# A change to a kernel

A Trainium2 kernel in raw Bass. Each change is traced through the code before it is run; then its result is given, and at the end why.

## The inputs

The reference program's inputs, by name, type and shape:

~~~text
x: float32 [4, 512, 512]
ctx_512: float32 [4, 512, 128]
mask_SxS2_bk1: bool [512, 512]
mask_BxS2_bf0: bool [4, 512]
L0_xattn_Wq: float32 [128, 128]
L0_xattn_bq: float32 [128]
L0_xattn_Wk: float32 [128, 128]
L0_xattn_bk: float32 [128]
L0_ffn_router_w: float32 [512, 8]
L0_ffn_gate_up_w: float32 [8, 512, 512]
L0_ffn_down_w: float32 [8, 256, 512]
L0_ffn_shared_gate_w: float32 [512, 256]
L0_ffn_shared_up_w: float32 [512, 256]
L0_ffn_shared_down_w: float32 [256, 512]
~~~

## The kernel

This version passes the check below. Parts that the changes do not touch are left out, as marked.

~~~python
import numpy as np
import concourse.bass as bass
from concourse import mybir
from contextlib import ExitStack
P = 128
B, S, D, H = 4, 512, 512, 128
T = B * S
TILES = T // P
RT = S // P
KC = D // P
E, K, I = 8, 2, 256
IC = I // P
SHARED = 0
CH = 2
ROUTED = (K * T + E * (P - 1)) // P
JOBS = TILES + ROUTED
EPS = 1e-5
SCALING = float(H) ** -0.5
BIG = 3e38
MASKED = -1e30
SCRATCH = 2048
XS = 4
X2S = 6
TS = 3
LAG = 2
AHEAD = 2
ROW = D + E
CHUNKS = 3 * (E + 1)
EARLY = 3 * (E - 1)
NC = K * TILES
BOUNDS = (0, 2, 3, 5, 7, 9, 11, 13, 14, 15, 16, 17, 18, 19, 20, 21, 21)
BIAS = 8
CAREFUL = 8
READY = EARLY + 1
LAST = CHUNKS - 3
PARTS = ((0, 8), (8, 16), (16, 24), (24, 28), (28, NC))
FIRST = TILES - LAG
def build(nc, x, ctx, mask, kpad, wq, bq, wk, bk, router_w, gate_up_w, down_w, sg_w, su_w, sd_w, out):
    f32r = mybir.dt.float32r
    f32, bf16, f16, i32, u8 = mybir.dt.float32, mybir.dt.bfloat16, mybir.dt.float16, mybir.dt.int32, mybir.dt.uint8
    ALU, ACT, X = mybir.AluOpType, mybir.ActivationFunctionType, mybir.AxisListType.X
    x_t = x.rearrange("b (r p) d -> (b r) p d", p=P)
    out_t = out.rearrange("(t p) d -> t p d", p=P)
    xn_dram = nc.dram_tensor("xn_rows", (T, ROW), f32, kind="Internal").ap()
    xn_t = xn_dram.rearrange("(t p) d -> t p d", p=P)
    stack = ExitStack()
    with stack:
        def sem(name):
            return stack.enter_context(nc.semaphore(name))
        def sems(name, n=XS):
            return [sem(f"{name}{i}") for i in range(n)]
        top_of = [(nc.sbuf_base + 31) // 32 * 32]
        size = {f32: 4, f32r: 4, bf16: 2, f16: 2, i32: 4, u8: 1}
        def at(offset, name, shape, dt=f32):
            return nc.alloc_sbuf_tensor_at(name, shape, dt, offset=offset, align_bytes=32)
        def new(name, shape, dt=f32):
            offset = top_of[0]
            top_of[0] = (offset + int(np.prod(shape[1:])) * size[dt] + 31) // 32 * 32
            assert top_of[0] <= nc.sbuf_usable_end
            return at(offset, name, shape, dt)
        def here():
            return top_of[0]
        gu_hi_at = here()
        gu_hi = new("gu_hi", [P, E + 1, KC, 2 * I], f32r)
        dn_hi_at = here()
        dn_hi = new("dn_hi", [P, E + 1, IC, D], f32r)
        gu_lo_at = here()
        gu_lo = new("gu_lo", [P, E + 1, KC, 2 * I], bf16)
        dn_lo_at = here()
        dn_lo = new("dn_lo", [P, E + 1, IC, D], bf16)
        ctx_in = at(gu_hi_at + 6 * 8192, "ctx_in", [P, TILES, H])
        qkT = at(gu_hi_at + 7 * 8192, "qkT", [P, 2 * T])
        ctxT = at(dn_hi_at + 6 * 4096, "ctxT", [P, 2, S])
        mask_pen = at(dn_hi_at + 7 * 4096, "mask_pen", [P, RT, S], bf16)
        kpad_pen = at(dn_hi_at + 8 * 4096, "kpad_pen", [P, B, S], bf16)
        mask_in = at(gu_lo_at + 6 * 4096, "mask_in", [P, RT, S], u8)
        kpad_in = at(gu_lo_at + 6 * 4096 + 2048, "kpad_in", [P, B, S], u8)
        xn = at(gu_lo_at + 7 * 4096, "xn", [P, XS, D])
        wqk = at(dn_lo_at + 6 * 2048, "wqk", [P, 2, H])
        wqkT = at(dn_lo_at + 6 * 2048 + 1024, "wqkT", [P, 2, H])
        pen = at(dn_lo_at + 7 * 2048, "pen", [P, XS, S], bf16)
        pen1 = at(gu_lo_at + 6 * 4096, "pen1", [P, RT, S], bf16)
        x_hi_at = here()
        x_hi = new("x_hi", [P, TS, KC, P], f32r)
        x_lo_at = here()
        x_lo = new("x_lo", [P, TS, KC, P], f32r)
        x_bf_at = here()
        x_bf = new("x_bf", [P, TS, KC, P], bf16)
        h = new("h", [P, 2, I])
        h_hi = new("h_hi", [P, 2, IC, P], f32r)
        h_lo = new("h_lo", [P, 2, IC, P], f32r)
        h_bf = new("h_bf", [P, 2, IC, P], bf16)
        stage = new("stage", [P, 3, CH, D])
        x2_at = here()
        x2 = new("x2", [P, X2S, D])
        xin_at = here()
        xin = new("xin", [P, XS, D])
        new("xg_end", [P, XS * E])
        y = at(x2_at, "y", [P, XS, D])
        xg = at(xin_at, "xg", [P, XS, ROW])
        arena = [x2_at + XS * D * 4]
        def old(name, shape, dt=f32):
            offset = arena[0]
            arena[0] = (offset + int(np.prod(shape[1:])) * size[dt] + 31) // 32 * 32
            assert arena[0] <= xin_at + XS * D * 4
            return at(offset, name, shape, dt)
        oh = old("oh", [P, K, TILES * E])
        eq_at = arena[0]
        eq = old("eq", [P, TILES, E])
        lgs = old("lgs", [P, TILES, E])
        both = at(eq_at, "both", [P, K, TILES * E])
        both2_at = arena[0]
        both2 = old("both2", [P, K, TILES * E])
        hole = at(both2_at, "hole", [P, ROUTED])
        as_large = at(both2_at, "as_large", [P, 2, E, E])
        place = old("place", [P, TILES, E])
        other = at(arena[0], "other", [P, XS - 1, ROUTED])
        larger = at(arena[0], "larger", [P, 2, E, E])
        cmp = old("cmp", [P, E, TILES])
        ecmp = at(x2_at + XS * D * 4, "ecmp", [P, ROUTED, E], bf16)
        G = old("G", [P, ROUTED, NC], f16)
        R = old("R", [P, ROUTED, NC], f16)
        OB = [at(gu_hi_at + 8 * 8192 + 2 * P * first, f"OB{first}", [P, P, end - first], f16) for first, end in PARTS]
        rows_wide = at(x_hi_at + 2048, "rows_wide", [P, P, NC // 4], f16)
        jobs_wide = at(dn_hi_at + 8 * 4096, "jobs_wide", [P, ROUTED, NC], f16)
        ident = new("ident", [P, P])
        ones = new("ones", [P, P], bf16)
# ... lines 128 to 139 left out
        efl = new("efl", [P, ROUTED])
        ohs = at(x_bf_at + 1024, "ohs", [P, (TILES + 2) * E], bf16)
        p8 = at(x_bf_at + 1024 + 288, "p8", [P, TILES, E])
        top = new("top", [P, K, TILES])
        best = new("best", [P, TILES])
# ... lines 145 to 171 left out
        spent = new("spent", [P, 1])
        zeros = at(x2_at + (X2S - 1) * D * 4, "zeros", [P, D])
        qT = qkT[:, 0:T]
        kT = qkT[:, T:2 * T]
        bank = [stack.enter_context(nc.psum_tensor(f"bank{i}", [P, 512], f32)) for i in range(8)]
# ... lines 177 to 184 left out
        def ps_g(n):
            return bank[0] if n >= TILES - 1 and n % 2 else bank[4]
        def ps_y(n):
            return bank[1] if n >= FIRST - 1 and n % 2 else bank[6]
        def pen_of(t):
            return pen1[:, t % RT, :] if t // RT == 1 else pen[:, t % XS, :]
        def ps_hT(n):
            return bank[7] if n == TILES - 1 else bank[5]
        def rows_T(n):
            src = ps_xT[n % 2 if n >= TILES else 0]
            return src[:].rearrange("p (k t) -> p k t", k=KC)
        ld_w, ld_b, ld_ctx0, ld_ctx1, ld_ctx, ld_mask, ld_rw = (
            sem("ld_w"), sem("ld_b"), sem("ld_ctx0"), sem("ld_ctx1"), sem("ld_ctx"), sem("ld_mask"), sem("ld_rw"))
        ld_x, ld_st, st_xn, st_y = sems("ld_x"), sems("ld_st", 3), sems("st_xn"), sems("st_y", X2S)
        gt_xg, add_y = sems("gt_xg"), sems("add_y")
        st_trash, st_p8 = sem("st_trash"), sem("st_p8")
        c_ident, c_half, c_table, zero_s = sem("c_ident"), sem("c_half"), sem("c_table"), sem("zero_s")
        hi_s, lo_s, lolast_s, rwhi_s, rwlo_s = sem("hi_s"), sem("lo_s"), sem("lolast_s"), sem("rwhi_s"), sem("rwlo_s")
        bq_ready, wT_ps, wT_ready, ctxT_ps, ctxT_ready, proj_ps, proj_ready = (
            sem("bq_ready"), sem("wT_ps"), sem("wT_ready"), sem("ctxT_ps"), sem("ctxT_ready"), sem("proj_ps"),
            sem("proj_ready"))
        pen_ready, pens_s, pen_s = sem("pen_ready"), sem("pens_s"), sem("pen_s")
        score_ps, raw_s, max_s, nbias_s, exp_s, rinv_s, x2_s = (
            sem("score_ps"), sem("raw_s"), sem("max_s"), sem("nbias_s"), sem("exp_s"), sem("rinv_s"), sem("x2_s"))
        bn1_s, bn2_s, mv1_s, mv2_s, ve_s, rstd_s, nrstd_s, nmr_s, xn_s = (
            sem("bn1_s"), sem("bn2_s"), sem("mv1_s"), sem("mv2_s"), sem("ve_s"), sem("rstd_s"), sem("nrstd_s"), sem("nmr_s"), sem("xn_s"))
        xT_ps, xhi_s, xbf_s, xlo_s, logit_ps = (
            sem("xT_ps"), sem("xhi_s"), sem("xbf_s"), sem("xlo_s"), sem("logit_ps"))
        g_ps, act_s, sm_s, h_s, hT_ps, hhi_s, hbf_s, hlo_s, y_ps, y_s = (
            sem("g_ps"), sem("act_s"), sem("sm_s"), sem("h_s"), sem("hT_ps"), sem("hhi_s"), sem("hbf_s"), sem("hlo_s"),
            sem("y_ps"), sem("y_s"))
        lgs_s, pexp_s, p8_s, oh_s, ohs_s, rank_ps, G_s, R_s, OB_s, map_ps, wide_s, expert_s, row_s, table_s, scatter_s, need_s = (
            sem("lgs_s"), sem("pexp_s"), sem("p8_s"), sem("oh_s"), sem("ohs_s"), sem("rank_ps"), sem("G_s"), sem("R_s"),
            sem("OB_s"), sem("map_ps"), sem("wide_s"), sem("expert_s"), sem("row_s"), sem("table_s"), sem("scatter_s"), sem("need_s"))
        pool_step, dve_step, ylast_s = sem("pool_step"), sem("dve_step"), sem("ylast_s")
        block = stack.enter_context(nc.Block())
        gu_src = gate_up_w.rearrange("e (k p) f -> e p k f", p=P)
        dn_src = down_w.rearrange("e (k p) d -> e p k d", p=P)
        def third(pair, c):
            place, i = c // 3, c % 3
            return pair[0][:, place, CH * i:CH * (i + 1), :] if i < 2 else pair[1][:, place]
        def chunks(s):
            return range(BOUNDS[s], BOUNDS[s + 1])
        def stored_xn(t):
            return 16 * (t // XS + 1)
        def stored_y(t):
            return 16 * (t // X2S + 1)
        @block.sync
        def _(sp):
            ctx_rows = ctx.rearrange("b (r p) h -> p (b r) h", p=P)
            sp.dma_start(wqk[:, 0, :], wq).then_inc(ld_w, 16)
            sp.dma_start(wqk[:, 1, :], wk).then_inc(ld_w, 16)
            sp.dma_start(ctx_in[:, 0:RT], ctx_rows[:, 0:RT]).then_inc(ld_ctx0, 16)
            for t in range(AHEAD):
                sp.dma_start(xin[:, t, :], x_t[t]).then_inc(ld_x[t], 16)
            for i in range(2):
                for half, w in enumerate((sg_w, su_w)):
                    sp.dma_start(stage[:, i, :, half * I:(half + 1) * I],
                                 w.rearrange("(k p) f -> p k f", p=P)[:, CH * i:CH * (i + 1), :]).then_inc(ld_st[i], 16)
            sp.dma_start(ctx_in[:, RT:2 * RT], ctx_rows[:, RT:2 * RT]).then_inc(ld_ctx1, 16)
            for t in range(AHEAD, XS):
                sp.dma_start(xin[:, t, :], x_t[t]).then_inc(ld_x[t], 16)
            sp.dma_start(rw[:], router_w.rearrange("(k p) e -> p k e", p=P)).then_inc(ld_rw, 16)
            sp.dma_start(stage[:, 2], sd_w.rearrange("(k p) d -> p k d", p=P)).then_inc(ld_st[2], 16)
            sp.dma_start(ctx_in[:, 2 * RT:], ctx_rows[:, 2 * RT:]).then_inc(ld_ctx, 16)
            def weights(c):
                expert, i = c // 3 - 1, c % 3
                sp.wait_ge(lo_s, c - 2)
                src = gu_src[expert, :, CH * i:CH * (i + 1), :] if i < 2 else dn_src[expert]
                sp.dma_start(stage[:, i], src).then_inc(ld_st[i], 16)
            def x_load(t):
                sp.wait_ge(x2_s, t - XS + 1)
                sp.dma_start(xin[:, t % XS, :], x_t[t]).then_inc(ld_x[t % XS], 16)
            def xn_store(t):
                sp.wait_ge(xn_s, t + 1)
                sp.dma_start(xn_t[t][:, 0:D], xn[:, t % XS, :]).then_inc(st_xn[t % XS], 16)
            def y_store(t):
                sp.wait_ge(y_s, t + 1)
                sp.dma_start(out_t[t], x2[:, t % X2S, :]).then_inc(st_y[t % X2S], 16)
            for s in range(TILES):
                if s + XS < TILES:
                    x_load(s + XS)
                for c in chunks(s)[0:1]:
                    weights(c + 3)
                if 0 <= s - LAG - 1 < TILES - LAG - 2:
                    y_store(s - LAG - 1)
                for c in chunks(s)[1:]:
                    weights(c + 3)
                xn_store(s)
# ... lines 274 to 281 left out
        def _(pool):
            steps = [0]
            def then(ins):
                steps[0] += 1
                ins.then_inc(pool_step, 1)
                pool.wait_ge(pool_step, steps[0])
            g = nc.gpsimd
            def iota(dst, pattern, base_, mult):
                return g.iota(dst, pattern=pattern, base=base_, channel_multiplier=mult,
                              allow_small_or_imprecise_dtypes=True)
            then(g.memset(ident[:], 0.0))
# ... lines 293 to 305 left out
            g.memset(ones[:], 1.0)
            g.memset(below[:], 1.0)
            then(g.memset(triangle[:], 1.0))
            g.affine_select(out=below[:], in_=below[:], compare_op=ALU.is_gt, fill=0.0, base=0,
                            pattern=[[1, E], [-1, E]], channel_multiplier=0)
            g.affine_select(out=triangle[:], in_=triangle[:], compare_op=ALU.is_gt, fill=0.0, base=0,
                            pattern=[[1, P]], channel_multiplier=-1).then_inc(c_table, 1)
            def inv_std(r, first, end, number):
                g.tensor_scalar(ve[:, r, first:end], mv[:, r, first:end, 1], EPS, None, ALU.add).then_inc(ve_s, 1)
                pool.wait_ge(ve_s, number)
                g.tensor_tensor(rstd[:, r, first:end], ve[:, r, first:end], mhalf[:, first:end], ALU.pow).then_inc(rstd_s, 1)
            def negated_std(t):
                r = (t - AHEAD) % XS
                g.tensor_scalar(nrstd[:, r:r + 1], rstd[:, r, 1:2], -1.0, None, ALU.mult).then_inc(nrstd_s, 1)
            def first_inv_std(t):
                pool.wait_ge(mv1_s, t + 1)
                inv_std((t - AHEAD) % XS, 1, 2, t + 1)
            def pair_inv_std(s):
                if s + AHEAD < TILES:
                    pool.wait_ge(mv1_s, s + AHEAD + 1)
                pool.wait_ge(mv2_s, s + 1)
                inv_std(s % XS, 0, 2 if s + AHEAD < TILES else 1, s + AHEAD + 1)
                pool.wait_ge(rstd_s, s + AHEAD + 1)
                if s < TILES - 1:
                    g.tensor_scalar(nmr[:, s % XS:s % XS + 1], mv[:, s % XS, 0, 0:1], rstd[:, s % XS, 0:1], -1.0,
                                    ALU.mult, ALU.mult).then_inc(nmr_s, 1)
                if BIAS <= s + AHEAD < TILES:
                    negated_std(s + AHEAD)
            def penalty(t):
                pool.wait_ge(max_s, t - XS + 1)
                g.tensor_tensor(pen[:, t % XS, :], mask_pen[:, t % RT, :], kpad_pen[:, t // RT, :],
                                ALU.add).then_inc(pen_s, 1)
            def low_part(c):
                pool.wait_ge(hi_s, c + 1)
                g.tensor_tensor(third((gu_lo, dn_lo), c), stage[:, c % 3], third((gu_hi, dn_hi), c).bitcast(f32),
                                ALU.subtract).then_inc(lo_s, 1)
            first_inv_std(0)
            low_part(0)
            first_inv_std(1)
            def clear_spare_rows():
                g.memset(zeros[:], 0.0).then_inc(zero_s, 1)
                pool.wait_ge(zero_s, 1)
                g.dma_start(out_t[TILES:TILES + XS].rearrange("r p d -> p r d"),
                            zeros[:].unsqueeze(1).to_broadcast([P, XS, D])).then_inc(st_trash, 16)
            def late_low(c):
                if c % 3 < 2:
                    t = TILES - XS + c % 3
                    pool.wait_ge(st_xn[t % XS], stored_xn(t))
                    pool.wait_ge(xT_ps, t + 1)
                else:
                    pool.wait_ge(max_s, TILES)
                low_part(c)
            for s in range(TILES):
                if s == TILES - 1:
                    late_low(EARLY)
                if s == 0:
                    pair_inv_std(s)
                    pool.wait_ge(pens_s, 2)
                    low_part(1)
                    clear_spare_rows()
                elif s == 1:
                    pair_inv_std(s)
                    pool.wait_ge(rwhi_s, 1)
                    g.tensor_tensor(rw_lo[:], rw[:], rw_hi[:].bitcast(f32), ALU.subtract).then_inc(rwlo_s, 1)
                    low_part(2)
                else:
                    if s + 2 in range(2 * RT, TILES):
                        penalty(s + 2)
                    for c in chunks(s)[0:1]:
                        low_part(c)
                    pair_inv_std(s)
                    for c in chunks(s)[1:]:
                        low_part(c)
            pool.wait_ge(pexp_s, TILES)
            g.tensor_scalar(p8[:], pexp[:], BIG, 1.0, ALU.min, ALU.add).then_inc(p8_s, 1)
            def gather(n):
                r = n % XS
                if n < TILES + XS:
                    pool.wait_ge(table_s, 1)
                else:
                    pool.wait_ge(h_s, n - XS + 1)
                g.indirect_dma_start(
                    out=xg[:, r, :], out_offset=None, in_=xn_dram,
                    in_offset=bass.IndirectOffsetOnAxis(ap=jgather[:, n - TILES:n - TILES + 1], axis=0),
                    bounds_check=T - 1).then_inc(gt_xg[r], 16)
            def needed(n, d):
                return pool.value_load(jneed[0:1, d - 1, n - TILES:n - TILES + 1], min_val=16,
                                       max_val=16 * (ROUTED // XS + 1))
            def scatter(n):
                r, turn = n % XS, (n - TILES) // XS
                first = n < TILES + 2 * XS - 1
                if n == TILES + 2 * XS - 1:
                    pool.wait_ge(need_s, XS - 1)
                need = [] if first else [needed(n, d) for d in range(1, XS)]
                pool.wait_ge(y_s, n + 1)
                if n == JOBS - 1:
                    pool.wait_ge(ylast_s, 1)
                for d in range(1, XS):
                    if not first:
                        pool.wait_ge(add_y[(n - d) % XS], need[d - 1])
                    elif n - d >= TILES:
                        pool.wait_ge(add_y[(n - d) % XS], 16 * ((n - d - TILES) // XS + 1))
                g.indirect_dma_start(
                    out=out, out_offset=bass.IndirectOffsetOnAxis(ap=jscatter[:, n - TILES:n - TILES + 1], axis=0),
                    in_=y[:, r, :], in_offset=None, bounds_check=T + XS * P - 1, compute_op=ALU.add).then_inc(add_y[r], 16)
            for t in range(TILES - XS, TILES):
                pool.wait_ge(st_xn[t % XS], stored_xn(t))
# ... lines 413 to 429 left out
        def _(act):
            a = nc.scalar
            act.dma_start(bqk[:, 0:1], bq.rearrange("(p o) -> p o", o=1)).then_inc(ld_b, 16)
            act.dma_start(bqk[:, 1:2], bk.rearrange("(p o) -> p o", o=1)).then_inc(ld_b, 16)
            act.dma_start(mask_in[:], mask.rearrange("(r p) s -> p r s", p=P)).then_inc(ld_mask, 16)
            act.dma_start(kpad_in[:].rearrange("p b s -> p (b s)"),
                          kpad.rearrange("b s -> (b s)").partition_broadcast(P)).then_inc(ld_mask, 16)
            def ctx_copy(b):
                act.wait_ge(ctxT_ps, b + 1)
                if b >= 2:
                    act.wait_ge(proj_ps, 2 * (b - 1))
                a.copy(ctxT[:, b % 2, :], ps_ctxT[b][:]).then_inc(ctxT_ready, 1)
            def projection(b, w):
                act.wait_ge(proj_ps, 2 * b + w + 1)
                a.activation((qT, kT)[w][:, b * S:(b + 1) * S], ps_proj[b][w][:], ACT.Identity, bias=bqk[:, w:w + 1],
                             scale=SCALING if w == 0 else 1.0).then_inc(proj_ready, 1)
            def expo(s):
                if s >= BIAS:
                    act.wait_ge(nrstd_s, s + 1 - BIAS)
                    act.wait_ge(max_s, s + 1)
                    a.mul(nbias[:, s % XS:s % XS + 1], rowmax[:, s % XS:s % XS + 1],
                          nrstd[:, (s - AHEAD) % XS:(s - AHEAD) % XS + 1]).then_inc(nbias_s, 1)
                act.wait_ge(nbias_s, s + 1)
                a.activation(ps_score[s % 2][:], ps_score[s % 2][:], ACT.Exp, bias=nbias[:, s % XS:s % XS + 1],
                             scale=rstd[:, (s - AHEAD) % XS, 1:2], accum_out=rowsum[:, s % XS:s % XS + 1]).then_inc(exp_s, 1)
            def high_part(c):
                act.wait_ge(ld_st[c % 3], 16 * (c // 3 + (2 if c % 3 < 2 else 1)))
                a.copy(third((gu_hi, dn_hi), c), stage[:, c % 3]).then_inc(hi_s, 1)
            def half_tanh(n):
                act.wait_ge(g_ps, n + 1)
                if n >= 2:
                    act.wait_ge(hT_ps, n - 1)
                a.activation(h[:, n % 2, :], ps_g(n)[:, 0:I], ACT.Tanh, scale=0.5).then_inc(act_s, 1)
            def x_high(n):
                act.wait_ge(xT_ps, n + 1)
                if n >= TS:
                    act.wait_ge(g_ps, n - TS + 1)
                    act.wait_ge(logit_ps, min(n - TS + 1, TILES))
                a.copy(x_hi[:, n % TS], rows_T(n)).then_inc(xhi_s, 1)
                a.copy(x_bf[:, n % TS], rows_T(n)).then_inc(xbf_s, 1)
            def h_high(n):
                act.wait_ge(hT_ps, n + 1)
                if n >= 2:
                    act.wait_ge(y_ps, n - 1)
                bank_ = ps_hT(n)[:, 0:I].rearrange("p (c t) -> p c t", c=IC)
                a.copy(h_hi[:, n % 2], bank_).then_inc(hhi_s, 1)
                a.copy(h_bf[:, n % 2], bank_).then_inc(hbf_s, 1)
            def chosen_exp(t):
                act.wait_ge(logit_ps, t + 1)
                a.activation(pexp[:, t, :], ps_logit[:, E * t:E * (t + 1)], ACT.Exp, scale=-1.0).then_inc(pexp_s, 1)
            def normal(s):
                act.wait_ge(nmr_s, s + 1)
                if s >= XS:
                    act.wait_ge(st_xn[s % XS], stored_xn(s - XS))
                    act.wait_ge(xT_ps, s - XS + 1)
                a.activation(xn[:, s % XS, :], x2[:, s % X2S, :], ACT.Identity, bias=nmr[:, s % XS:s % XS + 1],
                             scale=rstd[:, s % XS, 0:1]).then_inc(xn_s, 1)
            act.wait_ge(wT_ps, 1)
            a.copy(wqkT[:].rearrange("p w o -> p (w o)"), ps_wT[:, 0:2 * H]).then_inc(wT_ready, 1)
            ctx_copy(0)
            act.wait_ge(ld_b, 32)
            a.mul(bqk[:, 0:1], bqk[:, 0:1], SCALING).then_inc(bq_ready, 1)
            act.wait_ge(bq_ready, 1)
            projection(0, 0)
            projection(0, 1)
            high_part(0)
            def late_high(c):
                if c % 3 < 2:
                    act.wait_ge(score_ps, TILES)
                else:
                    act.wait_ge(pen_s, TILES - 2 * RT)
                high_part(c)
            for s in range(TILES):
                j = s - LAG
                expo(s)
                if s == 0:
                    high_part(1)
                    ctx_copy(1)
                    projection(1, 0)
                else:
                    normal(s - 1)
                if s in (5, 6):
                    projection(2, s - 5)
                if s in (9, 10):
                    projection(3, s - 9)
                if s == 1:
                    projection(1, 1)
                    act.wait_ge(ld_rw, 16)
                    a.copy(rw_hi[:], rw[:]).then_inc(rwhi_s, 1)
                    x_high(0)
                    high_part(2)
                if j >= 0:
                    if s == 2:
                        high_part(3)
                    half_tanh(j)
                    if s != 2:
                        for c in chunks(s)[0:1]:
                            high_part(c)
                    x_high(s - 1)
                    if s < TILES - 1:
                        h_high(j)
                        chosen_exp(j)
                    for c in chunks(s)[1:]:
                        high_part(c)
                    if s in (3, 7):
                        ctx_copy(2 if s == 3 else 3)
                if s == TILES - 2:
                    late_high(EARLY)
            chosen_exp(FIRST - 1)
            h_high(FIRST - 1)
            x_high(TILES - 1)
            chosen_exp(TILES - 2)
            late_high(EARLY + 1)
            late_high(EARLY + 2)
            act.wait_ge(lgs_s, 2)
            chosen_exp(TILES - 1)
            half_tanh(TILES - 2)
            a.copy(jobs_wide[:], jcolb[:].unsqueeze(2).to_broadcast([P, ROUTED, NC])).then_inc(wide_s, 1)
            a.copy(rows_wide[:], iotap[:].unsqueeze(2).to_broadcast([P, P, NC // 4])).then_inc(wide_s, 1)
            half_tanh(TILES - 1)
            act.wait_ge(c_half, 1)
            a.activation(spent[:], mhalf[:, 0:1], ACT.Silu)
            act.wait_ge(map_ps, len(PARTS))
            late_high(EARLY + 3)
            def silu(n):
                e = act.value_load(jexpert[0:1, n - TILES:n - TILES + 1], min_val=1, max_val=E)
                act.wait_ge(g_ps, n + 1)
                act.wait_ge(hT_ps, n - 1)
                a.activation(h[:, n % 2, :], ps_g(n)[:, 0:I], ACT.Silu,
                             scale=xg[:, n % XS, bass.ds(e + (D - 1), 1)]).then_inc(act_s, 1)
# ... lines 560 to 577 left out
        def _(dve):
            v = nc.vector
            def x_stats(t):
                r = (t - AHEAD) % XS
                dve.wait_ge(ld_x[t % XS], 16 * (t // XS + 1))
                v.bn_stats(bn[:, r, 1, :], xin[:, t % XS, :]).then_inc(bn1_s, 1)
            def x_mean(t):
                r = (t - AHEAD) % XS
                dve.wait_ge(bn1_s, t + 1)
                v.bn_aggr(mv[:, r, 1, :], bn[:, r, 1, :]).then_inc(mv1_s, 1)
            def x2_stats(t):
                dve.wait_ge(x2_s, t + 1)
                v.bn_stats(bn[:, t % XS, 0, :], x2[:, t % X2S, :]).then_inc(bn2_s, 1)
            def x2_mean(t):
                dve.wait_ge(bn2_s, t + 1)
                v.bn_aggr(mv[:, t % XS, 0, :], bn[:, t % XS, 0, :]).then_inc(mv2_s, 1)
            def raw_scores(t):
                dve.wait_ge(score_ps, t + 1)
                dve.wait_ge(mv1_s, t + 1)
                v.scalar_tensor_tensor(ps_score[t % 2][:], xin[:, t % XS, :], mv[:, (t - AHEAD) % XS, 1, 0:1],
                                       ps_score[t % 2][:], ALU.subtract, ALU.mult).then_inc(raw_s, 1)
            def mask_and_max(t):
                dve.wait_ge(raw_s, t + 1)
                if t < 2 * RT:
                    dve.wait_ge(pens_s, t // RT + 1)
                else:
                    dve.wait_ge(pen_s, t - 2 * RT + 1)
                v.tensor_tensor_reduce(out=ps_score[t % 2][:], in0=ps_score[t % 2][:], in1=pen_of(t), scale=1.0,
                                       scalar=MASKED / 2, op0=ALU.add, op1=ALU.max,
                                       accum_out=rowmax[:, t % XS:t % XS + 1]).then_inc(max_s, 1)
            def neg_max(t):
                dve.wait_ge(max_s, t + 1)
                dve.wait_ge(rstd_s, t + 1)
                v.tensor_scalar(nbias[:, t % XS:t % XS + 1], rowmax[:, t % XS:t % XS + 1],
                                rstd[:, (t - AHEAD) % XS, 1:2], -1.0, ALU.mult, ALU.mult).then_inc(nbias_s, 1)
            def inv_sum(t):
                dve.wait_ge(exp_s, t + 1)
                v.reciprocal(rinv[:, t % XS:t % XS + 1], rowsum[:, t % XS:t % XS + 1]).then_inc(rinv_s, 1)
            def residual(t):
                dve.wait_ge(rinv_s, t + 1)
                if t >= X2S:
                    dve.wait_ge(st_y[t % X2S], stored_y(t - X2S))
                elif t == X2S - 1:
                    dve.wait_ge(st_trash, 16)
                v.scalar_tensor_tensor(x2[:, t % X2S, :], ps_score[t % 2][:], rinv[:, t % XS:t % XS + 1],
                                       xin[:, t % XS, :], ALU.mult, ALU.add).then_inc(x2_s, 1)
            def x_low(n):
                dve.wait_ge(xbf_s, n + 1)
                if n >= TS:
                    dve.wait_ge(g_ps, n - TS + 1)
                    dve.wait_ge(logit_ps, min(n - TS + 1, TILES))
                v.tensor_tensor(x_lo[:, n % TS], rows_T(n), x_hi[:, n % TS].bitcast(f32), ALU.subtract).then_inc(xlo_s, 1)
            def h_low(n):
                dve.wait_ge(hbf_s, n + 1)
                if n >= 2:
                    dve.wait_ge(y_ps, n - 1)
                v.tensor_tensor(h_lo[:, n % 2], ps_hT(n)[:, 0:I].rearrange("p (c t) -> p c t", c=IC),
                                h_hi[:, n % 2].bitcast(f32), ALU.subtract).then_inc(hlo_s, 1)
            def gated_shared(n):
                dve.wait_ge(act_s, n + 1)
                v.scalar_tensor_tensor(h[:, n % 2, :], h[:, n % 2, :], 1.0, ps_g(n)[:, 0:I], ALU.add,
                                       ALU.mult).then_inc(sm_s, 1)
                dve.wait_ge(sm_s, n + 1)
                v.scalar_tensor_tensor(h[:, n % 2, :], ps_g(n)[:, I:2 * I], 0.5, h[:, n % 2, :], ALU.mult,
                                       ALU.mult).then_inc(h_s, 1)
            def y_shared(n):
                dve.wait_ge(y_ps, n + 1)
                dve.wait_ge(xn_s, n + 1)
                v.tensor_tensor(x2[:, n % X2S, :], ps_y(n)[:], x2[:, n % X2S, :], ALU.add).then_inc(y_s, 1)
            def penalties(b):
                dve.wait_ge(pen_ready, 2)
                v.tensor_tensor((pen, pen1)[b][:], mask_pen[:], kpad_pen[:, b, :].unsqueeze(1).to_broadcast([P, RT, S]),
                                ALU.add).then_inc(pens_s, 1)
            x_stats(0)
            x_mean(0)
            dve.wait_ge(ld_mask, 32)
            v.tensor_scalar(mask_pen[:], mask_in[:], MASKED, None, ALU.mult).then_inc(pen_ready, 1)
            v.tensor_scalar(kpad_pen[:], kpad_in[:], MASKED, None, ALU.mult).then_inc(pen_ready, 1)
            penalties(0)
            for s in range(TILES):
                j = s - LAG
                raw_scores(s)
                mask_and_max(s)
                if s < BIAS:
                    neg_max(s)
                if s == 0:
                    x_stats(1)
                    x_mean(1)
                elif s == 1:
                    penalties(1)
                else:
                    x_low(j)
                if LAG <= s < TILES - AHEAD:
                    x_stats(s + AHEAD)
                if j >= 1:
                    h_low(j - 1)
                if LAG <= s < TILES - AHEAD:
                    x_mean(s + AHEAD)
                inv_sum(s)
                residual(s)
                if s == TILES - 1:
                    x2_stats(s)
                    x2_mean(s)
                if j >= 0:
                    gated_shared(j)
                if s < TILES - 1:
                    x2_stats(s)
                    if j >= 1:
                        y_shared(j - 1)
                    x2_mean(s)
                    if s < LAG:
                        x_stats(s + AHEAD)
                        x_mean(s + AHEAD)
            steps = [0]
            def then(ins):
                steps[0] += 1
                ins.then_inc(dve_step, 1)
                dve.wait_ge(dve_step, steps[0])
            def wide(column, shape):
                return column.unsqueeze(2).to_broadcast(shape)
            def fetch(part, first, end):
                dve.wait_ge(logit_ps, end)
                if part == 0:
                    dve.wait_ge(pexp_s, end)
                    dve.wait_ge(st_y[(TILES - X2S) % X2S], stored_y(TILES - X2S))
                else:
                    dve.wait_ge(pexp_s, end - 1)
                    dve.wait_ge(st_y[(TILES - X2S + 1) % X2S], stored_y(TILES - X2S + 1))
                v.tensor_copy(lgs[:, first:end, :].rearrange("p t e -> p (t e)"), ps_logit[:, E * first:E * end]).then_inc(lgs_s, 1)
                dve.wait_ge(lgs_s, part + 1)
            def choose(k, first, end):
                n = end - first
                src = lgs[:, first:end, :]
                ids = idx8[:].unsqueeze(1).to_broadcast([P, n, E])
                chosen = oh[:, k].rearrange("p (t e) -> p t e", e=E)[:, first:end, :]
                then(v.tensor_reduce(top[:, k, first:end], src, X, ALU.max))
                then(v.tensor_tensor(eq[:, first:end, :], src, wide(top[:, k, first:end], [P, n, E]), ALU.is_equal))
                then(v.tensor_tensor(eq[:, first:end, :], eq[:, first:end, :], ids, ALU.mult))
                then(v.tensor_reduce(best[:, first:end], eq[:, first:end, :], X, ALU.max))
                then(v.tensor_tensor(chosen, ids, wide(best[:, first:end], [P, n, E]), ALU.is_equal))
                if k == 0:
                    then(v.scalar_tensor_tensor(src, chosen, -BIG, src, ALU.mult, ALU.add))
            def sum_of_choices(first, end):
                v.tensor_tensor(ohs[:, (first + 1) * E:(end + 1) * E], oh[:, 0, first * E:end * E], oh[:, 1, first * E:end * E],
                                ALU.add).then_inc(ohs_s, 1)
            def clear_ends():
                dve.wait_ge(g_ps, FIRST)
                dve.wait_ge(logit_ps, FIRST)
                v.memset(ohs[:, 0:E], 0.0)
                v.memset(ohs[:, (TILES + 1) * E:], 0.0)
            def choose_both(first, end):
# ... lines 729 to 733 left out
                then(v.tensor_tensor(as_large[:], seen, own, ALU.is_ge))
                then(v.tensor_tensor(as_large[:], as_large[:], below[:].unsqueeze(1).to_broadcast([P, n, E, E]), ALU.mult))
                then(v.tensor_tensor(larger[:], larger[:], as_large[:], ALU.max))
                then(v.tensor_reduce(eq[:, first:end, :], larger[:], X, ALU.add))
                v.tensor_scalar(ohs[:, (first + 1) * E:(end + 1) * E].rearrange("p (t e) -> p t e", e=E),
                                eq[:, first:end, :], float(K), None, ALU.is_lt).then_inc(ohs_s, 1)
                for k in range(K):
                    v.tensor_scalar(oh[:, k].rearrange("p (t e) -> p t e", e=E)[:, first:end, :], eq[:, first:end, :],
                                    float(k), None, ALU.is_equal).then_inc(oh_s, 1)
            def last_normal():
                t = TILES - 1
                dve.wait_ge(rstd_s, t + AHEAD + 1)
                dve.wait_ge(st_xn[t % XS], stored_xn(t - XS))
                dve.wait_ge(xT_ps, t - XS + 1)
                v.tensor_scalar(xn[:, t % XS, :], x2[:, t % X2S, :], mv[:, t % XS, 0, 0:1], rstd[:, t % XS, 0:1],
                                ALU.subtract, ALU.mult).then_inc(xn_s, 1)
            def weights_of_choices():
                dve.wait_ge(p8_s, 1)
                v.reciprocal(p8[:], p8[:]).then_inc(p8_s, 1)
            def count():
                dve.wait_ge(rank_ps, 1)
                then(v.tensor_tensor(cmp[:], wide(ps_rank[:, TILES * E:], [P, E, TILES]), k128[:].unsqueeze(1).to_broadcast([P, E, TILES]), ALU.is_gt))
                then(v.tensor_reduce(ntile[:, 4:], cmp[:], X, ALU.add))
                then(v.tensor_tensor_scan(base[:], ones[:, 0:E], ntile[:, 3:3 + E], 0.0, ALU.mult, ALU.add))
                then(v.scalar_tensor_tensor(place[:], base[:].unsqueeze(1).to_broadcast([P, TILES, E]), float(P),
                                            ps_rank[:, 0:TILES * E].rearrange("p (t e) -> p t e", e=E), ALU.mult, ALU.add))
            def place_of_choice():
                dve.wait_ge(oh_s, K)
                then(v.tensor_tensor(both2[:], oh[:], place[:].rearrange("p t e -> p (t e)").unsqueeze(1).to_broadcast(
                    [P, K, TILES * E]), ALU.mult))
                with nc.allow_low_precision("whole numbers"):
                    then(v.tensor_reduce(slot[:], both2[:].rearrange("p k (t e) -> p (k t) e", e=E), X, ALU.add))
                v.tensor_scalar(job[:], slot[:], 7, None, ALU.logical_shift_right)
                then(v.tensor_scalar(row[:], slot[:], P - 1, None, ALU.bitwise_and))
                then(v.tensor_copy(jobf[:], job[:]))
                v.tensor_copy(rowf[:], row[:]).then_inc(row_s, 1)
            def job_of_choice():
                dve.wait_ge(wide_s, 2)
                v.tensor_tensor(G[:], jobs_wide[:], jobf[:].unsqueeze(1).to_broadcast([P, ROUTED, NC]),
                                ALU.is_equal).then_inc(G_s, 1)
                dve.wait_ge(G_s, 1)
                v.tensor_tensor(R[:], G[:], tokens[:].unsqueeze(1).to_broadcast([P, ROUTED, NC]), ALU.mult).then_inc(R_s, 1)
            def row_of_choice(part):
                first, end = PARTS[part]
                n = end - first
                dve.wait_ge(row_s, 1)
                v.tensor_tensor(OB[part][:], rows_wide[:, :, 0:n], rowf[:, first:end].unsqueeze(1).to_broadcast([P, P, n]),
                                ALU.is_equal).then_inc(OB_s, 1)
            def job_experts():
                then(v.tensor_tensor(ends[:], base[:], ntile[:, 4:], ALU.add))
                then(v.tensor_tensor(ecmp[:], wide(jcol[:], [P, ROUTED, E]),
                                     ends[:].unsqueeze(1).to_broadcast([P, ROUTED, E]), ALU.is_ge))
                then(v.tensor_reduce(efl[:], ecmp[:], X, ALU.add))
                then(v.tensor_scalar(jexpert[:], efl[:], float(E - 1), 1.0, ALU.min, ALU.add))
                v.tensor_scalar(jlow[:], jexpert[:, 0:CAREFUL], 3.0, 3.0, ALU.mult, ALU.add).then_inc(expert_s, 1)
            def scatter_waits():
                for d in range(1, XS):
                    then(v.tensor_tensor(other[:, d - 1, d:], efl[:, d:], efl[:, 0:ROUTED - d], ALU.not_equal))
                    v.scalar_tensor_tensor(jneed[:, d - 1, d:], other[:, d - 1, d:], 16.0, turns16[:, 0:ROUTED - d],
                                           ALU.mult, ALU.add).then_inc(need_s, 1)
            def rows_to_gather():
                dve.wait_ge(map_ps, len(PARTS))
                v.tensor_scalar(jgather[:], ps_map, -1.0, 0.0, ALU.add, ALU.max).then_inc(table_s, 1)
            def rows_to_scatter():
                then(v.tensor_scalar(hole[:], ps_map, 0.0, None, ALU.is_equal))
                then(v.tensor_tensor(hole[:], hole[:], pidx[:, 0:ROUTED], ALU.mult))
                v.scalar_tensor_tensor(jscatter[:], ps_map, -1.0, hole[:], ALU.add, ALU.add).then_inc(scatter_s, 1)
            def last_low(c):
                if c % 3 < 2:
                    t = TILES - 2 + c % 3
                    dve.wait_ge(st_xn[t % XS], stored_xn(t))
                    dve.wait_ge(xT_ps, t + 1)
                else:
                    dve.wait_ge(max_s, TILES)
                dve.wait_ge(hi_s, c + 1)
                v.tensor_tensor(third((gu_lo, dn_lo), c), stage[:, c % 3], third((gu_hi, dn_hi), c).bitcast(f32),
                                ALU.subtract).then_inc(lolast_s, 1)
# ... lines 811 to 838 left out
            def gated(n):
                e = dve.value_load(jexpert[0:1, n - TILES:n - TILES + 1], min_val=1, max_val=E)
                dve.wait_ge(act_s, n + 1)
                v.scalar_tensor_tensor(h[:, n % 2, :], ps_g(n)[:, I:2 * I], xg[:, n % XS, bass.ds(e + (D - 1), 1)],
                                       h[:, n % 2, :], ALU.mult, ALU.mult).then_inc(h_s, 1)
            def y_routed(n):
                dve.wait_ge(y_ps, n + 1)
                if n < TILES + XS:
                    dve.wait_ge(st_y[n % XS], 16 * ((TILES - 1 - n % XS) // X2S + 1))
                else:
                    dve.wait_ge(add_y[n % XS], 16 * ((n - TILES) // XS))
                v.tensor_copy(y[:, n % XS, :], ps_y(n)[:]).then_inc(y_s, 1)
# ... lines 851 to 869 left out
        def _(pe):
            tn = nc.tensor
            def ctx_transpose(b):
                pe.wait_ge((ld_ctx0, ld_ctx1, ld_ctx, ld_ctx)[b], 16)
                if b == 1:
                    pe.wait_ge(wT_ready, 1)
                elif b:
                    pe.wait_ge(proj_ready, 3 * (b - 1))
                for r in range(RT):
                    last = tn.transpose(ps_ctxT[b][:, r * P:(r + 1) * P], ctx_in[:, b * RT + r, :], ident[:])
                last.then_inc(ctxT_ps, 1)
            def projection(b, w):
                pe.wait_ge(ctxT_ready, b + 1)
                if b == 0:
                    pe.wait_ge(wT_ready, 1)
                elif w:
                    pe.wait_ge(proj_ready, 2 if b == 1 else 2 * b + 1)
                tn.matmul(ps_proj[b][w][:], wqkT[:, w, :], ctxT[:, b % 2, :], start=True, stop=True).then_inc(proj_ps, 1)
            def scores(t):
                pe.wait_ge(proj_ready, 2 * (t // RT + 1))
                if t >= 2:
                    pe.wait_ge(x2_s, t - 1)
                tn.matmul(ps_score[t % 2][:], qT[:, t * P:(t + 1) * P], kT[:, (t // RT) * S:(t // RT + 1) * S], start=True,
                          stop=True).then_inc(score_ps, 1)
            def xn_transpose(t):
                pe.wait_ge(xn_s, t + 1)
                if t:
                    pe.wait_ge(xbf_s, t)
                    pe.wait_ge(xlo_s, t)
                for k in range(KC):
                    last = tn.transpose(ps_xT[0][:, k * P:(k + 1) * P], xn[:, t % XS, k * P:(k + 1) * P], ident[:])
                last.then_inc(xT_ps, 1)
# ... lines 902 to 916 left out
            def gate_up_high(n, e):
                pe.wait_ge(xhi_s, n + 1)
                if n == TILES - 1:
                    pe.wait_ge(x2_s, n)
                elif n > TILES + 1:
                    pe.wait_ge(h_s, n - 1)
                elif n:
                    pe.wait_ge(h_s, min(n, TILES))
                for k in range(KC):
                    tn.matmul(ps_g(n)[:], x_hi[:, n % TS, k, :], gu_hi[:, e, k, :], start=(k == 0), stop=False)
            def gate_up_low(n, e):
                pe.wait_ge(xbf_s, n + 1)
                for k in range(KC):
                    tn.matmul(ps_g(n)[:], x_bf[:, n % TS, k, :], gu_lo[:, e, k, :], start=False, stop=False)
            def logit_product(t, i):
                dst = ps_logit[:, E * t:E * (t + 1)]
                x_part = x_hi if i < KC else x_lo
                last = tn.matmul(dst, x_part[:, t % TS, i % KC, :], rw_hi[:, i % KC, :], start=(i == 0),
                                 stop=(i == 2 * KC - 1))
                if i < KC:
                    tn.matmul(dst, x_bf[:, t % TS, i, :], rw_lo[:, i, :], start=False, stop=False)
                if i == 2 * KC - 1:
                    last.then_inc(logit_ps, 1)
            def gate_up_low_and_logits(n, e):
                pe.wait_ge(pexp_s, n)
                pe.wait_ge(xbf_s, n + 1)
                for k in range(KC):
                    logit_product(n, k)
                    tn.matmul(ps_g(n)[:], x_bf[:, n % TS, k, :], gu_lo[:, e, k, :], start=False, stop=False)
# ... lines 946 to 961 left out
            def gate_up_rest(n, e):
                pe.wait_ge(xlo_s, n + 1)
                for k in range(KC):
                    last = tn.matmul(ps_g(n)[:], x_lo[:, n % TS, k, :], gu_hi[:, e, k, :], start=False, stop=(k == KC - 1))
                last.then_inc(g_ps, 1)
            def h_transpose(n):
                pe.wait_ge(h_s, n + 1)
                if n == TILES:
                    pe.wait_ge(hlo_s, n - 1)
                    pe.wait_ge(hbf_s, n - 1)
                elif n and n != TILES - 1:
                    pe.wait_ge(hlo_s, n)
                    pe.wait_ge(hbf_s, n)
                for c in range(IC):
                    last = tn.transpose(ps_hT(n)[:, c * P:(c + 1) * P], h[:, n % 2, c * P:(c + 1) * P], ident[:])
                last.then_inc(hT_ps, 1)
            def down(n, e):
                pe.wait_ge(hhi_s, n + 1)
                if n == FIRST - 1:
                    pe.wait_ge(x2_s, TILES)
                elif n >= FIRST:
                    pe.wait_ge(y_s, n - 1)
                elif n:
                    pe.wait_ge(y_s, n)
                for c in range(IC):
# ... lines 987 to 994 left out
            def ranks():
                pe.wait_ge(ohs_s, 2)
                pe.wait_ge(c_table, 1)
                tn.matmul(ps_rank, ones[:], ohs[:, 0:(TILES + 1) * E], start=True, stop=False)
                for d in range(2, TILES + 1):
                    tn.matmul(ps_rank[:, d * E:], ones[:], ohs[:, E:(TILES + 2 - d) * E], start=False, stop=False)
                last = tn.matmul(ps_rank, triangle[:], ohs[:, E:], start=False, stop=True)
                last.then_inc(rank_ps, 1)
            def job_rows(part):
                first, end = PARTS[part]
                pe.wait_ge(OB_s, part + 1)
                for i in range(first, end):
                    last = tn.matmul(ps_map, OB[part][:, :, i - first], R[:, :, i], start=(i == 0), stop=(i == NC - 1))
                last.then_inc(map_ps, 1)
            def keep_busy(count, spare=bank[2]):
                for _ in range(count):
                    tn.transpose(spare[:, 0:P], ident[:], ident[:])
# ... lines 1012 to 1028 left out
            for s in range(TILES):
                j = s - LAG
                if j >= 0:
                    gate_up_high(j, SHARED)
# ... lines 1033 to 1055 left out
                if 1 <= j < FIRST - 1:
                    down_and_logits(j - 1, SHARED, j)
                elif j >= 1:
                    down(j - 1, SHARED)
                if 0 <= j < FIRST - 1:
# ... lines 1061 to 1095 left out
            def x_transpose(n):
                pe.wait_ge(gt_xg[n % XS], 16 * ((n - TILES) // XS + 1))
                if n > TILES + 1:
                    pe.wait_ge(xbf_s, n - 1)
                    pe.wait_ge(xlo_s, n - 1)
                elif n == TILES:
                    pe.wait_ge(xbf_s, TILES)
                    pe.wait_ge(xlo_s, TILES)
                for k in range(KC):
                    last = tn.transpose(ps_xT[n % 2][:, k * P:(k + 1) * P], xg[:, n % XS, k * P:(k + 1) * P], ident[:])
                last.then_inc(xT_ps, 1)
            pe.wait_ge(expert_s, 1)
            x_transpose(TILES)
            before = None
            for n in range(TILES, JOBS):
                e = pe.value_load(jexpert[0:1, n - TILES:n - TILES + 1], min_val=0, max_val=E)
# ... lines 1112 to 1129 left out
_INS = ['x', 'ctx_512', 'mask_SxS2_bk1', 'mask_BxS2_bf0', 'L0_xattn_Wq', 'L0_xattn_bq', 'L0_xattn_Wk',
        'L0_xattn_bk', 'L0_ffn_router_w', 'L0_ffn_gate_up_w', 'L0_ffn_down_w', 'L0_ffn_shared_gate_w',
        'L0_ffn_shared_up_w', 'L0_ffn_shared_down_w']
def kernel(**inputs):
# ... lines 1134 to 1137 left out
    for name in _INS:
        a = np.ascontiguousarray(inputs[name])
        arrays[f"in_{name}"] = a
        args.append(nc.dram_tensor(f"in_{name}", a.shape, mybir.dt.from_np(a.dtype), kind="ExternalInput").ap())
    args.append(nc.dram_tensor("out_rows", (T + XS * P, D), mybir.dt.float32, kind="ExternalOutput").ap())
# ... lines 1143 to 1146 left out
~~~

## The check

Each version is built for the chip and then run in the instruction-level simulator with its race detector on. The run must end, and the outputs must be finite and agree with the reference within bounds. A version can fail by a data race, a semaphore race, a deadlock, NaN or inf, wrong values, a read of memory that it has not written, or a refusal by the build. The simulator fills memory that was never written with NaN and refuses most reads of bytes that still belong to an earlier tile.

## Change 1, to the kernel above

~~~diff
--- before.py
+++ after.py
@@ -217,6 +217,7 @@
             sem("lgs_s"), sem("pexp_s"), sem("p8_s"), sem("oh_s"), sem("ohs_s"), sem("rank_ps"), sem("G_s"), sem("R_s"),
             sem("OB_s"), sem("map_ps"), sem("wide_s"), sem("expert_s"), sem("row_s"), sem("table_s"), sem("scatter_s"), sem("need_s"))
         pool_step, dve_step, ylast_s = sem("pool_step"), sem("dve_step"), sem("ylast_s")
+        kpad_s = sem("kpad_s")
         block = stack.enter_context(nc.Block())
         gu_src = gate_up_w.rearrange("e (k p) f -> e p k f", p=P)
         dn_src = down_w.rearrange("e (k p) d -> e p k d", p=P)
@@ -332,6 +333,7 @@
                 if BIAS <= s + AHEAD < TILES:
                     negated_std(s + AHEAD)
             def penalty(t):
+                pool.wait_ge(kpad_s, 1)
                 pool.wait_ge(max_s, t - XS + 1)
                 g.tensor_tensor(pen[:, t % XS, :], mask_pen[:, t % RT, :], kpad_pen[:, t // RT, :],
                                 ALU.add).then_inc(pen_s, 1)
@@ -340,6 +342,7 @@
                 g.tensor_tensor(third((gu_lo, dn_lo), c), stage[:, c % 3], third((gu_hi, dn_hi), c).bitcast(f32),
                                 ALU.subtract).then_inc(lo_s, 1)
             first_inv_std(0)
+            pool.wait_ge(pens_s, 2)
             low_part(0)
             first_inv_std(1)
             def clear_spare_rows():
@@ -359,15 +362,18 @@
                 if s == TILES - 1:
                     late_low(EARLY)
                 if s == 0:
+                    low_part(1)
                     pair_inv_std(s)
-                    pool.wait_ge(pens_s, 2)
-                    low_part(1)
-                    clear_spare_rows()
                 elif s == 1:
                     pair_inv_std(s)
                     pool.wait_ge(rwhi_s, 1)
                     g.tensor_tensor(rw_lo[:], rw[:], rw_hi[:].bitcast(f32), ALU.subtract).then_inc(rwlo_s, 1)
                     low_part(2)
+                    clear_spare_rows()
+                elif s == 2:
+                    pair_inv_std(s)
+                    for c in chunks(s):
+                        low_part(c)
                 else:
                     if s + 2 in range(2 * RT, TILES):
                         penalty(s + 2)
@@ -505,6 +511,8 @@
                 if s == 0:
                     high_part(1)
                     ctx_copy(1)
+                    act.wait_ge(ld_mask, 32)
+                    a.mul(kpad_pen[:, 2:, :], kpad_in[:, 2:, :], MASKED).then_inc(kpad_s, 1)
                     projection(1, 0)
                 else:
                     normal(s - 1)
@@ -519,12 +527,9 @@
                     x_high(0)
                     high_part(2)
                 if j >= 0:
-                    if s == 2:
-                        high_part(3)
                     half_tanh(j)
-                    if s != 2:
-                        for c in chunks(s)[0:1]:
-                            high_part(c)
+                    for c in chunks(s)[0:1]:
+                        high_part(c)
                     x_high(s - 1)
                     if s < TILES - 1:
                         h_high(j)
@@ -652,8 +657,9 @@
             x_mean(0)
             dve.wait_ge(ld_mask, 32)
             v.tensor_scalar(mask_pen[:], mask_in[:], MASKED, None, ALU.mult).then_inc(pen_ready, 1)
-            v.tensor_scalar(kpad_pen[:], kpad_in[:], MASKED, None, ALU.mult).then_inc(pen_ready, 1)
+            v.tensor_scalar(kpad_pen[:, 0:2, :], kpad_in[:, 0:2, :], MASKED, None, ALU.mult).then_inc(pen_ready, 1)
             penalties(0)
+            penalties(1)
             for s in range(TILES):
                 j = s - LAG
                 raw_scores(s)
@@ -664,7 +670,8 @@
                     x_stats(1)
                     x_mean(1)
                 elif s == 1:
-                    penalties(1)
+                    x_stats(3)
+                    x_mean(3)
                 else:
                     x_low(j)
                 if LAG <= s < TILES - AHEAD:
@@ -685,9 +692,9 @@
                     if j >= 1:
                         y_shared(j - 1)
                     x2_mean(s)
-                    if s < LAG:
-                        x_stats(s + AHEAD)
-                        x_mean(s + AHEAD)
+                    if s == 0:
+                        x_stats(2)
+                        x_mean(2)
             steps = [0]
             def then(ins):
                 steps[0] += 1
~~~

### Trace

1. Hunks in order.
 - A semaphore `kpad_s` is created.
 - Pool `penalty(t)` gains a wait on `kpad_s` >= 1.
 - Pool waits `pens_s` >= 2 before `low_part(0)`.
 - Pool at s=0 does `low_part(1)` then `pair_inv_std(0)`. `clear_spare_rows()` moves to s=1. At s=2 the pair comes before all the chunks.
 - ACT at s=0 gains `a.mul(kpad_pen[:, 2:, :], kpad_in[:, 2:, :], MASKED)` behind `ld_mask` >= 32.
 - ACT at s=2 does `half_tanh(0)` before `high_part(3)`.
 - DVE converts only `kpad_pen[:, 0:2]`, and `penalties(1)` moves ahead of the loop.
 - DVE at s=1 does `x_stats(3)`/`x_mean(3)` early. The tail of s=0 keeps `x_stats(2)`/`x_mean(2)`.

2. Start of the Pool queue. Could the wait `pens_s` >= 2 close a cycle? DVE runs `x_stats(0)`, `x_mean(0)`, a wait on `ld_mask`, two conversions, `penalties(0)` and `penalties(1)`. Both penalties wait `pen_ready` >= 2, which the two conversions supply. Nothing there waits for Pool, so `pens_s` reaches 2. `first_inv_std(0)` was issued earlier, so `rstd_s` = 1 also arrives.

3. Pool `first_inv_std(1)` needs `mv1_s` >= 2, from `x_mean(1)` in DVE s=0. That follows `neg_max(0)`, which needs `rstd_s` >= 1. Pool `low_part(0)` ahead of it needs `hi_s` >= 1, and ACT issues `high_part(0)` before the loop. `low_part(1)` needs `hi_s` >= 2, which comes after `expo(0)`, which needs `nbias_s` >= 1 from `neg_max(0)`. No edge returns to Pool beyond `rstd_s` = 1, so this chain advances.

4. `pair_inv_std(0)` needs `mv1_s` >= 3 and `mv2_s` >= 1. DVE at s=0 ends with `x2_mean(0)` and then `x_mean(2)`, giving `mv1_s` = 3. `pair_inv_std(1)` needs 4, and `x_mean(3)` supplies it in s=1. At s=2, `LAG <= s` gives `x_stats(4)` and count 5. Each t from 0 to 15 is still counted once and in order. For t=3, r = (3-2)%4 = 1, so `bn[:, 1, 1]` and `mv[:, 1, 1]` are written; t=7 is the next user of slot 1. t=3 reads `xin[:, 3]`, loaded by the early sp loop over `range(AHEAD, XS)`. No slot is reused too soon.

5. Chunks: `BOUNDS` gives chunks(0) = 0,1, chunks(1) = 2, chunks(2) = 3,4. Pool now takes 0, 1, 2, 3, 4 in the same count order. At s=2 `penalty(4)` was never called, since 4 is outside range(8,16). sp's `weights(6)` waits `lo_s` >= 4, meaning `low_part(3)`, now behind `pair_inv_std(2)`. That pair needs `mv1_s` >= 5, from x tile 4. `x_load(4)` is issued in sp s=0, ahead of `weights(6)`, so there is no loop.

6. ACT at s=2: does `half_tanh(0)` before `high_part(3)` stall anything? It waits `g_ps` >= 1, from the shared gate/up product over chunks 0 and 1. Some PE lines are left out, but the printed products of token tile 0 read expert index 0, while chunk 3 is expert place 1. No printed edge makes `g_ps` = 1 depend on chunk 3.

7. `clear_spare_rows` writes `zeros`, which is x2 slot 5. `residual(5)` waits `st_trash` >= 16 through `elif t == X2S - 1`. Moving the call to Pool s=1 keeps it far before that. It needs only `zero_s`, so it closes.

8. Conversion of the key padding. By its address, `kpad_in` sits at gu_lo_at + 24576 + 2048, 4*512 = 2048 bytes long. Rows 2 and 3 of it occupy gu_lo_at + 24576 + 3072 to + 4095. `pen1` sits at gu_lo_at + 24576 with 4*512*2 = 4096 bytes. So `pen1[:, 3, :]` is exactly the bytes of `kpad_in[:, 2:, :]`. In the version before, one DVE instruction consumed all of `kpad_in`, and `penalties(1)` waited `pen_ready` >= 2 before overwriting it.

9. Who comes first now? DVE's `penalties(1)` writes all of `pen1` before its loop. It waits `pen_ready` >= 2, both increments from DVE, and neither covers the ACT read. It does not wait `kpad_s`. ACT's `a.mul` comes after `expo(0)`, which does `act.wait_ge(nbias_s, s + 1)`. The first `nbias_s` increment is `neg_max(0)` on DVE, issued after `raw_scores(0)` and `mask_and_max(0)`, themselves behind `penalties(1)`. The Trainium skill, on PSUM, states that the VectorE queue is strict FIFO.

10. Is this a race or a fixed order? ACT cannot reach `a.mul` before `neg_max(0)` completes, and `neg_max(0)` sits behind `penalties(1)` on the same engine. The same kernel publishes unsignalled DVE writes through a later increment: `clear_ends` has two `v.memset` with no increment, read by PE `ranks()` behind `ohs_s`. So the accesses are ordered, in the wrong direction: the write first, the read second, on every schedule. A detector that ignored in-order completion could report a race here instead, but those memsets argue against that.

11. What ACT reads: bf16 bytes of `pen1[:, 3, :]` taken as u8. An open entry is 0 * -1e30 plus the same, that is -0.0, bytes 0x00 and 0x80. A masked one, near -1e30, has a nonzero high byte, about 0xF1. So `kpad_pen[:, 2:]` becomes -0.0 at even keys and about 128 * -1e30 = -1.28e32 at odd keys, where the entry is open. bf16 holds this, so the value stays finite.

12. Consumers: `penalty(t)` for t = 8..15 reads `kpad_pen[:, t // RT, :]` with t // RT = 2 and 3. The new wait `kpad_s` >= 1 is met, but it only promises that the bad conversion is finished. At t=8, `pen[:, 0]` carries -1.28e32 on odd keys and `mask_and_max(8)` adds it. `expo(8)` then gives 0 for those keys. Batches 2 and 3 attend to about half their keys, so x2, the routing and the output rows 1024..2047 change. NaN would need a row with no key left, since rowsum 0 makes `rinv` infinite. Even keys stay open where `pen1` row 3 was open, so that is possible for unusual masks but not the expected course.

13. The rest of the operands: `a.mul` reads u8 SBUF and writes bf16 SBUF on ACT, both without PSUM. `kpad_pen[:, 0:2]` covers `penalties(0)` and `penalties(1)`, which read b = 0 and 1. Later users of that memory (gu_hi, gu_lo place 6 and dn_hi place 8) come after the score phase, as before.

14. Weighing: the waits advance, the counts match and slot reuse is sound. The fault certain on every schedule is that `pen1` overwrites `kpad_in` rows 2 and 3 before ACT converts them. The forecast is finite but wrong outputs for batches 2 and 3. A race report on the same pair comes second and NaN from a fully masked row third.

Verdict before the run: it gives wrong values (chance of passing: 3 in 100).

### Result

The version read memory that it had not written, or went out of bounds.

~~~text
RuntimeError: Attempt to read data for sbuf tensor kpad_in_59 (id: 16) accessed memory that's potentially conflicting with
  - pen1_64 (line 55, 
~~~

## Trying a fix

Steps 8 to 10 found it: the refused read of `kpad_in` is the added `a.mul`, and `pen1` is the tile over its bytes. Waiting at the present places would deadlock through `nbias_s`, so here the ACT conversion is moved ahead of the loop and `penalties(1)` waits for `kpad_s`.

~~~diff
--- before.py
+++ after.py
@@ -499,4 +499,6 @@
             projection(0, 0)
             projection(0, 1)
+            act.wait_ge(ld_mask, 32)
+            a.mul(kpad_pen[:, 2:, :], kpad_in[:, 2:, :], MASKED).then_inc(kpad_s, 1)
             high_part(0)
             def late_high(c):
@@ -512,6 +514,4 @@
                     high_part(1)
                     ctx_copy(1)
-                    act.wait_ge(ld_mask, 32)
-                    a.mul(kpad_pen[:, 2:, :], kpad_in[:, 2:, :], MASKED).then_inc(kpad_s, 1)
                     projection(1, 0)
                 else:
@@ -660,4 +660,5 @@
             v.tensor_scalar(kpad_pen[:, 0:2, :], kpad_in[:, 0:2, :], MASKED, None, ALU.mult).then_inc(pen_ready, 1)
             penalties(0)
+            dve.wait_ge(kpad_s, 1)
             penalties(1)
             for s in range(TILES):
~~~

ACT reads rows 2 and 3 before `pen1` is written, and `kpad_s` orders the two. ACT's printed waits ahead of the conversion concern loads, PE and its own results, none of them DVE, so no cycle appears. Pool's early wait on `pens_s` now also rests on ACT, which needs only the identity from Pool by then. The main risk is a fault among the moved `low_part` and `half_tanh` calls that the first error hid, since some PE waits are not printed. Chance of passing: 86 in 100.

The patched version passed the check.

The run confirms that the conversion before the loop, with `kpad_s` ahead of `penalties(1)`, passes; the patched version was not run on a chip. It cures the fault and keeps the split. Given up is the freedom of `penalties(1)` and `raw_scores(0)` to run before ACT's conversion: both now come behind it. `raw_scores(0)` came behind ACT's first two projections already, through `score_ps` and `proj_ready`; `penalties(1)` now does too. The wait in `penalty` is now redundant, since Pool has already waited for `pens_s` >= 2. That the conversion needs only the identity from Pool is likely, because PE lines are left out.

## Why change 1 failed

The rule that decides the case is in the check's own text: the simulator refuses most reads of bytes that still belong to an earlier tile. Here `pen1` is written over the unread rows before ACT converts them, so at that read the bytes belong to `pen1`.

Before the change, one DVE instruction converted all four rows, and `penalties(1)` waited for `pen_ready` >= 2.

A chip would be harmed: by the code's order ACT would convert penalty bytes as key padding. That outcome was not run.

The trace in hindsight. The place was found in steps 8 to 10; the verdict went wrong in step 14, which carried the values of steps 11 and 12 through to the outputs of a run that never reached them. Step 14 forecasts "finite but wrong outputs" and ranks only a race and NaN behind it. It was assumed that the simulator would let ACT read `pen1` bytes through the name `kpad_in`. Two `at(...)` calls give the overlap two names, and once step 9 had the write before the read, the check's rule stopped the run at `a.mul`, before any value in step 11 or 12 could count.

Step 13 is also false in saying that later users of this memory come after the score phase. `BOUNDS[12]` is 18, so `low_part(18)` writes gu_lo place 6 at s=12. That is harmless to `pen1`, whose last reader is t=7. The possible NaN of step 12 rests on the same wrong bytes, which the patched version no longer converts.

To carry over. When a change splits or delays the read of a staging buffer that shares bytes with another named tensor, compute the overlap of the part still unread and find which comes first, that read or the other tensor's write. If the write comes first, expect this simulator to refuse the read by name rather than carry wrong values to the output.
